# A change to a kernel

A Trainium2 kernel in raw Bass. Each change is traced through the code before it is run; then its result is given, and at the end why.

## The inputs

The reference program's inputs, by name, type and shape:

~~~text
x: float32 [16, 128, 128]
cond_256: float32 [16, 32]
fside_BxS_0: float32 [16, 128]
L0_cond_norm_w: float32 [128, 32]
L0_cond_up_w: float32 [1024, 128]
L0_cond_down_w: float32 [128, 512]
L1_cond_W_t1: float32 [128, 32]
L1_cond_b_t1: float32 [128]
L1_cond_W_t2: float32 [128, 128]
L1_cond_b_t2: float32 [128]
L1_cond_W_c: float32 [768, 128]
L1_cond_b_c: float32 [768]
L1_cond_W_qkv: float32 [384, 128]
L1_cond_b_qkv: float32 [384]
L1_cond_W_o: float32 [128, 128]
L1_cond_b_o: float32 [128]
L1_cond_W_f1: float32 [512, 128]
L1_cond_b_f1: float32 [512]
L1_cond_W_f2: float32 [128, 512]
L1_cond_b_f2: float32 [128]
L2_cond_weight: float32 [128]
L2_cond_bias: float32 [128]
L2_cond_lin_w: float32 [128, 32]
L2_cond_lin_b: float32 [128]
L3_cond_Wd: float32 [128, 128]
L3_cond_bd: float32 [128]
L3_cond_Wu: float32 [128, 128]
L3_cond_bu: float32 [128]
L3_cond_Wdd: float32 [16384, 32]
L3_cond_bdd: float32 [16384]
L3_cond_Wdu: float32 [16384, 32]
L3_cond_bdu: float32 [16384]
~~~

## The kernel

This version passes the check below. Parts that the changes do not touch are left out, as marked.

~~~python
from contextlib import ExitStack
import concourse.bass as bass
from concourse import mybir
ALU = mybir.AluOpType
ACT = mybir.ActivationFunctionType
F32 = mybir.dt.float32
BF16 = mybir.dt.bfloat16
F16 = mybir.dt.float16
AX_X = mybir.AxisListType.X
B = 16
P = 128
D = 128
FF = 512
NF = FF // D
CD = 32
NH = 16
DH = D // NH
# ... lines 18 to 23 stand in the diff
NPROD = 6
NROW = NPROD * DH
NROWM = NROW + 3
HB = NH // 2
# ... lines 28 to 32 left out
ROUND32 = 12582912.0
SM_SCALE = float(DH) ** -0.5
# ... lines 35 to 42 stand in the diff
def build_program(nc, t_in, out):
    ctx = ExitStack()
    with ctx:
# ... lines 46 to 50 left out
        s_banks = ctx.enter_context(nc.psum_tensor("s_banks", [P, 2, 512], F32))
        st_banks = ctx.enter_context(nc.psum_tensor("st_banks", [P, 2, 512], F32))
        bank7 = ctx.enter_context(nc.psum_tensor("bank7", [P, 512], F32))
        bk = [bank[0][:, :], bank[1][:, :], bank[2][:, :], s_banks[:, 0, :], s_banks[:, 1, :],
              st_banks[:, 0, :], st_banks[:, 1, :], bank7[:, :]]
        bk16 = [b.bitcast(F16) for b in bk]
        bkb = [b.bitcast(BF16) for b in bk]
        ident = sb("ident", [P, P])
# ... lines 59 to 63 left out
        wt = sb("wt", [P, NW])
# ... lines 65 to 70 left out
        condT = sb("condT", [P, B])
# ... lines 72 to 76 left out
        z1 = sb("z1", [P, 3, B])
        z2 = sb("z2", [P, 3, B])
        tanb = sb("tanb", [P, B])
        cvec = sb("cvec", [P, 6, B])
        boa1 = sb("boa1", [P, B])
        bfa2 = sb("bfa2", [P, B])
# ... lines 83 to 86 left out
        wdd_nat = sb("wdd_nat", [P, D * CD])
        wdu_nat = sb("wdu_nat", [P, D * CD])
        wdd_t = sb("wdd_t", [P, D * CD])
        wdu_t = wdd_nat
        hl_blocks = sb("hl_blocks", [P, 4, B])
# ... lines 92 to 97 left out
        x2 = sb("x2", [P, B, D])
# ... lines 99 to 115 left out
        xn = sb("xn", [P, D])
# ... lines 117 to 132 left out
        h2T = sb("h2T", [P, 2, D])
        g2T = sb("g2T", [P, 2, FF])
        fT = sb("fT", [P, D])
        x3 = sb("x3", [P, 2, D])
# ... lines 137 to 146 left out
        names = """ld_up ld_down ld_w ld_vec ld_cond ld_wdd ld_wdu ld_bias out_written ident_ready const_ready
# ... lines 148 to 152 left out
            hq_ready hqTp_done hqT_ready y_done x1_ready bn1_ready agg_ready var_ready rstd1_ready shift_ready
            xn_ready h1Tp_done h1T_ready qkv_done qk_ready split_part split_ready dup_ready kp_done qp_done kst_ready
            qst_ready s_done max_ready max_part m_ready q2_done q2_ready st_done probs_ready pv_done den_ready o_ready
            op_done oT_ready yp_done yT_ready y2_done x2_ready bn2_ready agg2_ready var2_ready rstd2_ready
            xn2_ready h2Tp_done h2T_ready f1_done g2_ready f2_done fT_ready f3_done x3_ready bn3_ready
            mv3_ready ve3_ready rstd3_ready xn3_ready xn3T_done outT_ready wnow_ready dn_done dT_ready up_done
            fin_ready pool_began stack_ready""".split()
        s = {n: sem(n) for n in names}
        s_x = [sem(f"ld_x{g}") for g in range(B // GROUP)]
# ... lines 162 to 175 stand in the diff
            return min(t + 1, B) if isinstance(t, int) else t + 1
        def col(ap, t):
            return ap[:, t] if isinstance(t, int) else ap[:, bass.ds(t, 1)]
        def tile(ap, t):
            return ap[:, t, :] if isinstance(t, int) else ap[:, bass.ds(t, 1), :].rearrange("p o d -> p (o d)")
        def pcol(ap, t):
            return ap[:, t:t + 1] if isinstance(t, int) else ap[:, bass.ds(t, 1)]
        def vec(r, n=1):
            return wt[:, VEC + r:VEC + r + n]
        block = ctx.enter_context(nc.Block())
        @block.sync
        def _(sp):
# ... lines 188 to 197 left out
            sp.dma_start(nat3(QKV, 3), rows(t_in["L1_cond_W_qkv"])).then_inc(s["ld_w"], 16)
            sp.dma_start(nat[:, WO:WO + D], t_in["L1_cond_W_o"]).then_inc(s["ld_w"], 16)
# ... lines 200 to 226 left out
        def _(pool):
            pool.memset(ident[:, :], 0.0).then_inc(s["const_ready"], 1)
# ... lines 229 to 233 left out
            pool.memset(stack[:, :, :, :, :], 0.0).then_inc(s["stack_ready"], 1)
            pool.memset(hl_blocks[:, :, :], 0.0).then_inc(s["stack_ready"], 1)
            pool.wait_ge(s["stack_ready"], 2)
            pool.memset(stack[:, :, 1, :, NROW:NROWM], 1.0).then_inc(s["stack_ready"], 1)
            pool.memset(vaug[:, :, :, :], 1.0).then_inc(s["stack_ready"], 1)
# ... lines 239 to 242 left out
            def quantise(t, lo):
                if on(t, lo, 2):
                    u = t - 2
                    i = (lo - 2) % 2
                    upto(pool, "hqTp_done", u - 1)
                    pool.wait_ge(s["qs_ready"], u + 1)
                    pool.sem_inc(s["pool_began"], 1)
# ... lines 250 to 275 stand in the diff
                pool.tensor_tensor(rstd[:, c], vtmp[:, 4, c], neghalf[:, c], ALU.pow).then_inc(s["rstd2_ready"], 1)
            def adapter(t, lo):
                if on(t, lo, 5):
                    i = (lo - 5) % 2
                    u = t - 5
                    pool.wait_ge(s["dw_ready"], 8)
# ... lines 282 to 284 left out
                    pool.tensor_tensor(wd_now[:, i, :], tile(wd_b, u), wd_base[:, :], ALU.add).then_inc(s["wnow_ready"], 1)
                    pool.tensor_tensor(wu_now[:, i, :], tile(wu_b, u), wu_base[:, :], ALU.add).then_inc(s["wnow_ready"], 1)
# ... lines 287 to 294 left out
        def _(pe):
            pe.wait_ge(s["ident_ready"], 1)
            def turn(b, c0, n=4, rows=P):
                for j in range(n):
                    mm = pe.transpose(bk[b][:, j * D:j * D + rows], nat[0:rows, c0 + j * D:c0 + (j + 1) * D],
                                      ident[0:rows, 0:rows])
                mm.then_inc(s["natT_done"], 1)
            pe.wait_ge(s["ld_cond"], 16 * 4)
            pe.transpose(bk[3][:, 0:B], cond4[:, :, :].rearrange("b q h -> b (q h)"), ident[0:B, 0:B])
            for j, w in enumerate((wt1_nat, normw_nat, linw_nat)):
                mm = pe.transpose(bk[3][0:CD, (j + 1) * D:(j + 2) * D], w[:, :], ident[:, :])
            mm.then_inc(s["small_done"], 1)
            pe.wait_ge(s["ld_up"], 16)
            turn(0, 0)
            turn(1, 512)
            pe.wait_ge(s["small_ready"], 2)
            for j in (1, 0, 2):
                mm = pe.matmul(bk[4][:, j * B:(j + 1) * B], small[:, j, :], condT[0:CD, :], start=True, stop=True)
            mm.then_inc(s["vec1_done"], 1)
# ... lines 314 to 336 stand in the diff
                    pe.wait_ge(s["hT_ready"], u + 1)
                    if lo - 2 >= 2:
                        pe.wait_ge(s["hid_ready"], u - 1)
                    for j in (1, 0):
                        mm = pe.matmul(bk[(1, 3)[j] + i], hT[:, i, :], wt[:, UP + j * FF:UP + (j + 1) * FF],
                                       start=True, stop=True)
                    mm.then_inc(s["u_done"], 1)
                if on(t, lo, 0):
                    pe.wait_ge(s["h0_ready"], t + 1)
                    upto(pe, "hT_ready", t)
                    pe.transpose(bk[0][:, 0:P], h0[:, lo % 2, :], ident[:, :]).then_inc(s["hTp_done"], 1)
# ... lines 348 to 353 stand in the diff
                                       start=(c == 0), stop=(c == NF - 1))
                    mm.then_inc(s["y_done"], 1)
# ... lines 356 to 390 stand in the diff
                for j in range(8):
                    mm = pe.matmul(bk[DW_BANK[n]][:, j * 64:(j + 1) * 64],
                                   w[:, :].rearrange("p (a l) -> p l a", l=32)[:, 8 * k + j, :], blocks,
                                   start=True, stop=True)
                mm.then_inc(s["dw_done"], 1)
# ... lines 396 to 399 left out
            def values(u, slot, hf):
                pe.wait_ge(s["probs_ready"], 2 * u + hf + 1)
                v = vaug[:, slot, :, :].rearrange("p h w -> p (h w)")
                for j, c, ch in heads(hf):
                    w = slice((2 * ch + j) * VW, (2 * ch + j) * VW + VN)
                    mm = pe.matmul(bk[7][:, w], probs[:, hf, j, c, :], v[:, w], start=True, stop=True)
                mm.then_inc(s["pv_done"], 1)
            def rows_of(j, n):
                return slice(ROW * j, ROW * j + n)
            def stacked(b, i, which, done):
                for c in range(NCH):
                    mm = pe.transpose(bkb[b][:, c * P:(c + 1) * P],
                                      stack[:, i, which, 2 * c:2 * c + 2, :].rearrange("p h r -> p (h r)"), identb[:, :])
                mm.then_inc(s[done], 1)
            def plain_scores(u, i, hf):
                upto(pe, "max_ready", 2 * u + hf)
                for j, c, ch in heads(hf):
                    r = rows_of(j, NROW)
                    mm = pe.matmul(s_banks[:, j, c * P:(c + 1) * P], qst[r, ch, :], kst[r, i, ch, :],
                                   start=True, stop=True)
                mm.then_inc(s["s_done"], 1)
            def turned_scores(u, i, hf):
                upto(pe, "probs_ready", 2 * u + hf)
                for j, c, ch in heads(hf):
                    r = rows_of(j, NROWM)
                    mm = pe.matmul(st_banks[:, j, c * P:(c + 1) * P], kst[r, i, ch, :], qst2[r, ch, :],
                                   start=True, stop=True)
# ... lines 427 to 432 stand in the diff
                    stacked(1, (lo - 2) % 4, 0, "qp_done")
                if on(t, lo, 0):
                    pe.wait_ge(s["xn_ready"], t + 1)
                    if lo >= 4:
                        pe.wait_ge(s["x2_ready"], t - 3)
                    pe.transpose(bk[0][:, 0:P], xn[:, :], ident[:, :]).then_inc(s["h1Tp_done"], 1)
# ... lines 439 to 446 stand in the diff
                    pe.wait_ge(s["m_ready"], b + 1)
                    pe.wait_ge(s["kst_ready"], min(t - 1, B) if isinstance(t, int) else t - 1)
                    stacked(2, (lo - 3) % 4, 0, "q2_done")
                if on(t, lo, 0):
                    pe.wait_ge(s["h1T_ready"], t + 1)
                    if lo == 1:
                        pe.wait_ge(s["qk_ready"], 2)
# ... lines 454 to 481 stand in the diff
                if on(t, lo, 3):
                    if lo == 3:
                        pe.wait_ge(s["dw_ready"], 4)
                    pe.wait_ge(s["q2_ready"], b + 1)
                    turned_scores(b, (lo - 3) % 2, 0)
                if on(t, lo, 4):
                    pe.wait_ge(s["yT_ready"], c + 1)
# ... lines 489 to 511 stand in the diff
                    u, i = t - 6, (lo - 6) % 2
# ... lines 513 to 515 left out
                if on(t, lo, 1):
# ... lines 517 to 520 left out
                    for c in range(NF):
                        mm = pe.matmul(bk[1 + i][:, c * P:(c + 1) * P], wt[:, WF1 + c * D:WF1 + (c + 1) * D], h2T[:, i, :],
                                       start=True, stop=True)
                    mm.then_inc(s["f1_done"], 1)
# ... lines 525 to 536 stand in the diff
                    upto(pe, "outT_ready", u)
                    pe.transpose(bk[5][:, 0:P], xn3[:, i, :], ident[:, :]).then_inc(s["xn3T_done"], 1)
                if on(t, lo, 6):
                    u, i = t - 6, (lo - 6) % 2
                    pe.wait_ge(s["dT_ready"], u + 1)
# ... lines 542 to 548 stand in the diff
            act.dma_start(normw_nat[:, :], t_in["L0_cond_norm_w"]).then_inc(s["ld_cond"], 16)
            act.dma_start(wt1_nat[:, :], t_in["L1_cond_W_t1"]).then_inc(s["ld_cond"], 16)
# ... lines 551 to 564 stand in the diff
                    act.wait_ge(s["rinv_ready"], t // GROUP + 1 if isinstance(t, int) else B // GROUP)
                    if lo >= 2:
                        act.wait_ge(s["hTp_done"], t - 1)
                    act.activation(h0[:, lo % 2, :], tile(x, t), ACT.Copy, scale=pcol(rinv, t)).then_inc(s["h0_ready"], 1)
# ... lines 569 to 572 left out
                if on(t, lo, 0):
                    act.wait_ge(s["hTp_done"], t + 1)
                    act.activation(hT[:, lo % 2, :], bk[0][:, 0:P], ACT.Copy, scale=pcol(scale0, t)).then_inc(s["hT_ready"], 1)
                if on(t, lo, 4):
# ... lines 577 to 595 stand in the diff
                k = n % 4
                act.copy(dst[:, 8 * k:8 * k + 8, :, :], bk[DW_BANK[n]].rearrange("p (l q b) -> p l q b", l=8, q=4)
                         ).then_inc(s["dw_ready"], 1)
            def attend(t, lo):
                b, c = t - 3, t - 4
                if on(t, lo, 0):
                    if lo == 0:
                        act.wait_ge(s["shift_ready"], 1)
                    if isinstance(t, int) is False or t >= STAT_PARTS[0].stop:
                        act.wait_ge(s["shift_ready"], 2)
                    upto(act, "h1Tp_done", t)
                    act.activation(xn[:, :], tile(x1, t), ACT.Identity, bias=pcol(shift, t), scale=pcol(rstd, t)
                                   ).then_inc(s["xn_ready"], 1)
                if on(t, lo, 2):
                    act.wait_ge(s["qp_done"], t - 2 + 1)
                    act.copy(qst[:, :, :].rearrange("p c k -> p (c k)"), bkb[1]).then_inc(s["qst_ready"], 1)
                if on(t, lo, 0):
                    act.wait_ge(s["h1Tp_done"], t + 1)
                    act.activation(h1T[:, :], bk[0][:, 0:P], ACT.Identity, bias=pcol(cvec[:, B1, :], t),
                                   scale=pcol(cvec[:, G1, :], t)).then_inc(s["h1T_ready"], 1)
                def exps(hf):
                    act.wait_ge(s["st_done"], 2 * b + hf + 1)
                    upto(act, "pv_done", 2 * b + hf - 1)
                    act.activation(probs[:, hf].rearrange("p j c q -> p j (c q)"), st_banks[:, :, :], ACT.Exp,
                                   scale=SM_SCALE).then_inc(s["probs_ready"], 1)
                if on(t, lo, 4):
                    act.wait_ge(s["op_done"], c + 1)
                    act.copy(oT[:, :], bk[0][:, 0:P]).then_inc(s["oT_ready"], 1)
                    act.wait_ge(s["yp_done"], c + 1)
                    act.activation(yT[:, :], bk[0][:, 0:P], ACT.Identity, bias=pcol(boa1, c),
                                   scale=pcol(cvec[:, A1, :], c)).then_inc(s["yT_ready"], 1)
                if on(t, lo, 3):
# ... lines 628 to 641 stand in the diff
                    act.wait_ge(s["dn_done"], u + 1)
# ... lines 643 to 649 stand in the diff
                    act.wait_ge(s["xn3T_done"], u + 1)
                    act.activation(outT[:, i, :], bk[5][:, 0:P], ACT.Identity, bias=pcol(c2[:, 1, :], u), scale=w2[:, :]
                                   ).then_inc(s["outT_ready"], 1)
                if on(t, lo, 1):
# ... lines 654 to 657 left out
                    for c in range(NF):
# ... lines 659 to 665 stand in the diff
            def squares(g):
                c = slice(GROUP * g, GROUP * (g + 1))
                dve.wait_ge(s_x[g], 16)
                dve.tensor_tensor(x1[:, c, :], x[:, c, :], x[:, c, :], ALU.mult).then_inc(s["ssq_ready"], 1)
                dve.wait_ge(s["ssq_ready"], 2 * g + 1)
                dve.tensor_reduce(ssq[:, 0, c], x1[:, c, :], AX_X, ALU.add).then_inc(s["ssq_ready"], 1)
                dve.wait_ge(s["ssq_ready"], 2 * g + 2)
                dve.tensor_scalar(ssq[:, 1, c], ssq[:, 0, c], 1.0 / D, 1e-6, ALU.mult, ALU.add).then_inc(s["ms_ready"], 1)
            dve.wait_ge(s["ident_ready"], 1)
            dve.tensor_copy(ident16[:, :], ident[:, :]).then_inc(s["ident16_ready"], 1)
            dve.tensor_copy(identb[:, :], ident[:, :]).then_inc(s["ident16_ready"], 1)
# ... lines 677 to 681 left out
            dve.tensor_copy(condT[:, :], bk[3][:, 0:B]).then_inc(s["small_ready"], 1)
            dve.tensor_copy(small[:, :, :].rearrange("p a d -> p (a d)"), bk[3][0:CD, D:4 * D]).then_inc(s["small_ready"], 1)
            dve.wait_ge(s["natT_done"], 1)
            dve.tensor_copy(wt[:, 0:512], bk[0]).then_inc(s["upT_ready"], 1)
            dve.wait_ge(s["vec1_done"], 1)
            dve.tensor_scalar(scale0[:, :], bk[4][:, B:2 * B], 1.0, None, ALU.add).then_inc(s["scale0_ready"], 1)
            dve.tensor_copy(z1[:, 2, :], bk[4][:, 0:B])
            dve.tensor_copy(z2[:, 1, :], bk[4][:, 2 * B:3 * B]).then_inc(s["z1_ready"], 1)
# ... lines 690 to 696 stand in the diff
            dve.tensor_scalar(down_q[:, :], down_nat[:, :], wmean[:, 2:3], ROUND32, ALU.mult, ALU.add
                              ).then_inc(s["wround_ready"], 1)
            dve.wait_ge(s["wround_ready"], 2)
# ... lines 700 to 718 stand in the diff
                dve.tensor_tensor(vtmp[:, 0, c], me, mo, ALU.add)
                dve.tensor_tensor(vtmp[:, 1, c], me, mo, ALU.subtract)
                dve.tensor_tensor(vtmp[:, 2, c], bnst[:, c, 2], bnst[:, c, 5], ALU.add).then_inc(s[agg], 1)
                dve.wait_ge(s[agg], 2 * n + 1)
                dve.tensor_scalar(negmean[:, c], vtmp[:, 0, c], -0.5, None, ALU.mult)
                dve.tensor_tensor(vtmp[:, 3, c], vtmp[:, 1, c], vtmp[:, 1, c], ALU.mult)
                dve.tensor_scalar(vtmp[:, 5, c], vtmp[:, 2, c], 1.0 / D, 1e-5, ALU.mult, ALU.add).then_inc(s[agg], 1)
                dve.wait_ge(s[agg], 2 * n + 2)
# ... lines 727 to 733 stand in the diff
                    u, i = t - 2, (lo - 2) % 2
# ... lines 735 to 737 left out
                    dve.tensor_tensor(hid[:, i, :], bk[1 + i], gate[:, i, :], ALU.mult).then_inc(s["hid_ready"], 1)
                if on(t, lo, 5):
                    u = t - 5
                    dve.wait_ge(s["y_done"], u + 1)
                    dve.scalar_tensor_tensor(out=tile(x1, u), in0=bk[6][:, 0:D], scalar=pcol(osc, u), in1=tile(x, u),
                                             op0=ALU.mult, op1=ALU.add).then_inc(s["x1_ready"], 1)
                if on(t, lo, 2):
                    u, i = t - 2, (lo - 2) % 2
                    dve.wait_ge(s["hid_ready"], u + 1)
                    dve.tensor_reduce(amax[:, i:i + 1], hid[:, i, :], AX_X, ALU.max, apply_absolute_value=True
                                      ).then_inc(s["amax_ready"], 1)
                if on(t, lo, 5):
                    u = t - 5
                    dve.wait_ge(s["x1_ready"], u + 1)
                    dve.bn_stats(tile(bnst, u), tile(x1, u)).then_inc(s["bn1_ready"], 1)
                if on(t, lo, 2):
                    u, i = t - 2, (lo - 2) % 2
                    dve.wait_ge(s["amax_ready"], u + 1)
                    dve.tensor_scalar(s127[:, i:i + 1], amax[:, i:i + 1], 1e-5, 1.0 / 127.0, ALU.max, ALU.mult
                                      ).then_inc(s["s127_ready"], 1)
                    dve.wait_ge(s["s127_ready"], u + 1)
# ... lines 759 to 769 stand in the diff
                    dve.tensor_scalar(c2[:, 0, :], tanb[:, :], vec(R_L2B), vec(R_L2W), ALU.add, ALU.mult
                                      ).then_inc(s["c2_ready"], 1)
                    dve.wait_ge(s["th1_ready"], 3)
# ... lines 773 to 788 stand in the diff
                                      ).then_inc(s["cvec_ready"], 1)
                    dve.wait_ge(s["vecT_ready"], 2)
                    dve.scalar_tensor_tensor(out=wd_base[:, :], in0=wt[:, BDD:BDD + D], scalar=0.1, in1=wt[:, WD:WD + D],
# ... lines 792 to 808 stand in the diff
                    dve.wait_ge(s["kp_done"], a + 1)
                    dve.tensor_copy(kst[:, (lo - 2) % 2].rearrange("p c k -> p (c k)"), bkb[2]).then_inc(s["kst_ready"], 1)
                if on(t, lo, 4):
                    dve.wait_ge(s["pv_done"], 2 * c + 2)
                    o_v = bk[7][:, 0:NH * VW].rearrange("p (h d) -> p h d", d=VW)
                    dve.reciprocal(rden[:, :], o_v[:, :, DH]).then_inc(s["den_ready"], 1)
                    dve.wait_ge(s["den_ready"], c + 1)
                    dve.tensor_tensor(o_tok[:, :].rearrange("p (h d) -> p h d", d=DH), o_v[:, :, 0:DH],
                                      rden[:, :].unsqueeze(2).broadcast_to([P, NH, DH]), ALU.mult).then_inc(s["o_ready"], 1)
                if on(t, lo, 3):
                    dve.wait_ge(s["q2_done"], b + 1)
                    dve.tensor_copy(qst2[:, :, :].rearrange("p c k -> p (c k)"), bkb[2]).then_inc(s["q2_ready"], 1)
                if on(t, lo, 0):
                    dve.wait_ge(s["qkv_done"], t + 1)
                    dve.tensor_tensor(qk[:, :, :].rearrange("p a d -> p (a d)"), bk[1][:, 0:2 * D], bqkv[:, 0:2 * D],
                                      ALU.add).then_inc(s["qk_ready"], 1)
# ... lines 825 to 836 left out
                    dve.tensor_tensor(tile(x2, c), bk[0][:, 0:D], tile(x1, c), ALU.add).then_inc(s["x2_ready"], 1)
# ... lines 838 to 858 left out
                if on(t, lo, 4):
                    dve.wait_ge(s["x2_ready"], c + 2)
                    dve.bn_stats(tile(bnst, c), tile(x2, c)).then_inc(s["bn2_ready"], 1)
                if on(t, lo, 2):
                    dve.wait_ge(s["max_ready"], 2 * a + 2)
# ... lines 864 to 867 left out
                    dve.wait_ge(s["max_part"], 3 * a + 2)
# ... lines 869 to 885 stand in the diff
                        dve.wait_ge(s["rstd2_ready"], 2)
                    dve.tensor_scalar(xn[:, :], tile(x2, t), pcol(negmean, t), pcol(rstd, t), ALU.add, ALU.mult
                                      ).then_inc(s["xn2_ready"], 1)
                if on(t, lo, 4):
                    u, i = t - 4, (lo - 4) % 2
                    upto(dve, "xn3T_done", u - 1)
                    dve.wait_ge(s["rstd3_ready"], u + 1)
                    dve.tensor_scalar(xn3[:, i, :], x3[:, i, :], mv3[:, i, 0:1], rstd3[:, i:i + 1], ALU.subtract, ALU.mult
                                      ).then_inc(s["xn3_ready"], 1)
# ... lines 895 to 901 stand in the diff
                    dve.wait_ge(s["bn3_ready"], u + 1)
                    dve.bn_aggr(mv3[:, i, :], st3[:, i, :]).then_inc(s["mv3_ready"], 1)
                    dve.wait_ge(s["mv3_ready"], u + 1)
                    dve.tensor_scalar(ve3[:, i:i + 1], mv3[:, i, 1:2], 1e-5, None, ALU.add).then_inc(s["ve3_ready"], 1)
                if on(t, lo, 6):
# ... lines 907 to 913 stand in the diff
        'L1_cond_b_f2', 'L2_cond_weight', 'L2_cond_bias', 'L2_cond_lin_w', 'L2_cond_lin_b', 'L3_cond_Wd',
# ... lines 915 to 930 left out
~~~

## The check

Each version is built for the chip and then run in the instruction-level simulator with its race detector on. The run must end, and the outputs must be finite and agree with the reference within bounds. A version can fail by a data race, a semaphore race, a deadlock, NaN or inf, wrong values, a read of memory that it has not written, or a refusal by the build. The simulator fills memory that was never written with NaN and refuses most reads of bytes that still belong to an earlier tile.

## Change 1, to the kernel above

~~~diff
--- before.py
+++ after.py
@@ -18,6 +18,7 @@
 GROUP = 4
 FAST = (8, 4)
 DEEP = (8, 4)
+AHEAD = 2
 WIDE = (4, 4)
 ROW = 64
 NCH = NH // 2
@@ -35,8 +36,8 @@
 UP, QKV, WO, WF1, WF2 = 0, 1024, 1408, 1536, 2048
 WC, WT2, WD, WU, BDD, BDU, VEC = 2560, 3328, 3456, 3584, 3712, 3840, 3968
 NW = 4096
-DW_BANK = (3, 4, 5, 6, 3, 4, 1, 2)
-STAT_PARTS = (slice(0, 12), slice(12, B))
+DW_BANK = (3, 5, 6, 7, 6, 7, 5, 6)
+STAT_PARTS = (slice(0, B // 2), slice(B // 2, B))
 R_FSIDE, R_BT1, R_BT2, R_BC, R_BO, R_BF1, R_BF2, R_L2W, R_L2B, R_LINB, R_BD, NVEC = (
     0, 16, 17, 18, 24, 25, 29, 30, 31, 32, 33, 34)
 G1, B1, G2, B2, A1, A2 = range(6)
@@ -162,14 +163,18 @@
         def upto(eng, name, n):
             if not isinstance(n, int) or n > 0:
                 eng.wait_ge(s[name], n)
-        def pipeline(eng, step, lag, first, unroll):
-            for t in range(first):
+        def pipeline(eng, step, lag, first, unroll, begun=0, then=None):
+            for t in range(begun, first):
                 step(t, t)
             with eng.Fori(0, (B - first) // unroll) as turn:
                 for i in range(unroll):
                     step(turn * unroll + (first + i), first + i)
             for t in range(B, B + lag):
                 step(t, t)
+                if then and t >= B + AHEAD:
+                    then(t - B - AHEAD, t - B - AHEAD)
+        def at(t, *steps):
+            return isinstance(t, int) and t in steps
         def on(t, lo, lag):
             return lo >= lag and not (isinstance(t, int) and t - lag >= B)
         def counted(t):
@@ -250,26 +255,30 @@
                     pool.tensor_scalar(hq[:, i, :], hid[:, i, :], qs[:, i:i + 1], ROUND16, ALU.mult, ALU.add
                                        ).then_inc(s["hq_ready"], 1)
             pipeline(pool, quantise, 2, *FAST)
-            for n, c in enumerate(STAT_PARTS):
+            def attention_norm(n):
+                c = STAT_PARTS[n]
                 pool.wait_ge(s["var_ready"], n + 1)
                 pool.tensor_tensor(rstd[:, c], vtmp[:, 4, c], neghalf[:, c], ALU.pow).then_inc(s["rstd1_ready"], 1)
                 pool.wait_ge(s["rstd1_ready"], n + 1)
                 pool.tensor_tensor(shift[:, c], negmean[:, c], rstd[:, c], ALU.mult).then_inc(s["shift_ready"], 1)
+            attention_norm(0)
             def duplicate(t, lo):
+                if at(t, 3):
+                    attention_norm(1)
                 if on(t, lo, 0):
                     i = lo % 4
                     pool.wait_ge(s["split_ready"], t + 1)
                     pool.sem_inc(s["pool_began"], 1)
                     q, k = stack32[:, i, 0], stack32[:, i, 1]
                     w = DH // 2
-                    def at(a, n):
+                    def piece(a, n):
                         return a[:, :, n * w:(n + 1) * w]
                     def twice(a, n):
-                        return at(a, n).unsqueeze(2).broadcast_to([P, NH, 2, w])
+                        return piece(a, n).unsqueeze(2).broadcast_to([P, NH, 2, w])
                     pool.tensor_copy(q[:, :, 3 * w:7 * w].rearrange("p h (r c) -> p h r c", r=2)[:, :, :, 0:w], twice(q, 0))
-                    pool.tensor_copy(at(q, 1), at(q, 4))
+                    pool.tensor_copy(piece(q, 1), piece(q, 4))
                     pool.tensor_copy(k[:, :, w:3 * w].rearrange("p h (r c) -> p h r c", r=2), twice(k, 0))
-                    pool.tensor_copy(at(k, 3), at(k, 4)).then_inc(s["dup_ready"], 1)
+                    pool.tensor_copy(piece(k, 3), piece(k, 4)).then_inc(s["dup_ready"], 1)
             pipeline(pool, duplicate, 0, *WIDE)
             for n, c in enumerate(STAT_PARTS):
                 pool.wait_ge(s["var2_ready"], n + 1)
@@ -314,23 +323,14 @@
             pe.wait_ge(s["dsum_ready"], 1)
             pe.wait_ge(s["const_ready"], 3)
             pe.matmul(bk[2][:, 0:1], ones[:, :], wmean[:, 0:1], start=True, stop=True).then_inc(s["dtot_done"], 1)
-            pe.wait_ge(s["ld_w"], 16 * 7)
-            turn(6, 1024)
-            turn(7, 1536)
-            pe.wait_ge(s["small_ready"], 2)
-            turn(3, 2048)
             pe.wait_ge(s["down16_ready"], 1)
             pe.wait_ge(s["ident16_ready"], 2)
             for c in range(NF):
                 mm = pe.transpose(bk16[5][:, c * D:(c + 1) * D], down_t16[:, c * D:(c + 1) * D], ident16[:, :])
             mm.then_inc(s["downT_done"], 1)
+            pe.wait_ge(s["upT_ready"], 2)
             pe.wait_ge(s["wmean_ready"], 1)
-            turn(2, 2560)
             pe.wait_ge(s["z1_ready"], 1)
-            turn(4, 3072)
-            pe.wait_ge(s["upT_ready"], 2)
-            pe.wait_ge(s["downT_ready"], 1)
-            pe.wait_ge(s["wts_ready"], 5)
             def mlp_a(t, lo):
                 if on(t, lo, 2):
                     u, i = t - 2, (lo - 2) % 2
@@ -348,6 +348,9 @@
                 if on(t, lo, 5):
                     u, i = t - 5, (lo - 5) % 2
                     pe.wait_ge(s["hqT_ready"], u + 1)
+                    if lo == 5:
+                        pe.wait_ge(s["downT_ready"], 1)
+                        pe.wait_ge(s["wts_ready"], 4)
                     upto(pe, "x1_ready", u)
                     for c in range(NF):
                         mm = pe.matmul(bk[6][:, 0:D], hqT[:, i, c * D:(c + 1) * D], down_wT[:, c, :],
@@ -356,35 +359,35 @@
                 if on(t, lo, 4):
                     u, i = t - 4, (lo - 4) % 2
                     pe.wait_ge(s["hq_ready"], u + 1)
+                    if lo == 4:
+                        pe.wait_ge(s["downT_ready"], 1)
                     upto(pe, "hqT_ready", u)
                     for c in range(NF):
                         mm = pe.transpose(bk16[5][:, c * D:(c + 1) * D], hq[:, i, c * D:(c + 1) * D], ident16[:, :])
                     mm.then_inc(s["hqTp_done"], 1)
-                if isinstance(t, int) and t == B:
+                if at(t, 0):
+                    pe.wait_ge(s["ld_w"], 16 * 7)
+                if at(t, 0, 1, 2, 3, 4):
+                    upto(pe, "wts_ready", t - 1)
+                    turn((7, 6)[t % 2], 1024 + 512 * t)
+                if at(t, 5):
                     pe.wait_ge(s["ld_vec"], 16 * 14)
+                    pe.wait_ge(s["wts_ready"], 5)
                     turn(7, WC + 1024, 3)
                     pe.transpose(bk[7][:, 3 * D:3 * D + NVEC], nat[0:NVEC, VEC:VEC + D], ident[0:NVEC, 0:NVEC]
                                  ).then_inc(s["natT_done"], 1)
-                if isinstance(t, int) and t == B + 2:
-                    pe.wait_ge(s["hT_ready"], B)
+                if at(t, 7):
+                    pe.wait_ge(s["vecT_ready"], 2)
                     pe.wait_ge(s["s1_ready"], 1)
-                    pe.matmul(bk[0][:, 0:B], wt[:, WT2:WT2 + D], z1[:, 2, :], start=True, stop=True
+                    pe.matmul(bk[7][:, 0:B], wt[:, WT2:WT2 + D], z1[:, 2, :], start=True, stop=True
                               ).then_inc(s["vec2_done"], 1)
-                if isinstance(t, int) and t == B + 3:
-                    pe.wait_ge(s["vecT_ready"], 2)
+                if at(t, B + 1):
+                    pe.wait_ge(s["z2_ready"], 1)
                     pe.wait_ge(s["s2_ready"], 1)
                     for j in range(6):
                         mm = pe.matmul(bk[7][:, j * B:(j + 1) * B], wt[:, WC + j * D:WC + (j + 1) * D], z2[:, 2, :],
                                        start=True, stop=True)
                     mm.then_inc(s["cvec_done"], 1)
-            pipeline(pe, mlp_a, 5, *FAST)
-            pe.wait_ge(s["hid_ready"], B)
-            pe.wait_ge(s["x1_ready"], B)
-            pe.wait_ge(s["hqT_ready"], B)
-            pe.wait_ge(s["z2_ready"], 1)
-            pe.wait_ge(s["cvec_ready"], 1)
-            pe.wait_ge(s["hl_ready"], 1)
-            pe.wait_ge(s["wddt_ready"], 1)
             blocks = hl_blocks[:, :, :].rearrange("p q b -> p (q b)")
             def adapter_weights(n):
                 w, k = (wdd_t, wdu_t)[n // 4], n % 4
@@ -427,6 +430,16 @@
                 mm.then_inc(s["st_done"], 1)
             def attend(t, lo):
                 a, b, c = t - 2, t - 3, t - 4
+                if at(t, 0):
+                    pe.wait_ge(s["hT_ready"], B)
+                    pe.wait_ge(s["hid_ready"], B)
+                if at(t, 1):
+                    pe.wait_ge(s["hl_ready"], 1)
+                    pe.wait_ge(s["wddt_ready"], 1)
+                    pe.wait_ge(s["hqT_ready"], B)
+                if at(t, 2):
+                    pe.wait_ge(s["x1_ready"], B)
+                    pe.wait_ge(s["cvec_ready"], 1)
                 if on(t, lo, 2):
                     pe.wait_ge(s["dup_ready"], a + 1)
                     pe.wait_ge(s["qk_ready"], 2 * min(t, B) if isinstance(t, int) else 2 * t)
@@ -439,8 +452,8 @@
                 if on(t, lo, 2):
                     upto(pe, "q2_ready", min(t - 3, B) if isinstance(t, int) else t - 3)
                     stacked(2, (lo - 2) % 4, 1, "kp_done")
-                if lo < 2:
-                    adapter_weights(2 * lo)
+                if at(t, 1, 2):
+                    adapter_weights(2 * t - 2)
                 if on(t, lo, 4):
                     values(c, lo % 4, 1)
                 if on(t, lo, 3):
@@ -454,28 +467,16 @@
                     upto(pe, "qst_ready", t - 1)
                     pe.matmul(bk[1][:, 0:3 * D], h1T[:, :], wt[:, QKV:QKV + 3 * D], start=True, stop=True
                               ).then_inc(s["qkv_done"], 1)
-                if isinstance(t, int) and t == B + 2:
-                    pe.wait_ge(s["max_ready"], 2 * B)
-                    pe.wait_ge(s["wddt_ready"], 2)
-                    adapter_weights(4)
-                if isinstance(t, int) and t == B + 3:
-                    pe.wait_ge(s["qst_ready"], B)
-                    adapter_weights(6)
                 if on(t, lo, 4):
                     pe.wait_ge(s["o_ready"], c + 1)
                     pe.wait_ge(s["h1T_ready"], counted(t))
                     pe.transpose(bk[0][:, 0:P], o_tok[:, :], ident[:, :]).then_inc(s["op_done"], 1)
                 if on(t, lo, 2):
                     if lo == 2:
-                        pe.wait_ge(s["dw_ready"], 2)
+                        pe.wait_ge(s["dw_ready"], 1)
                     pe.wait_ge(s["kst_ready"], a + 1)
                     pe.wait_ge(s["qst_ready"], a + 1)
                     plain_scores(a, (lo - 2) % 2, 0)
-                if isinstance(t, int) and t == B + 2:
-                    adapter_weights(5)
-                if isinstance(t, int) and t == B + 3:
-                    pe.wait_ge(s["q2_ready"], B)
-                    adapter_weights(7)
                 if on(t, lo, 4):
                     pe.wait_ge(s["oT_ready"], c + 1)
                     pe.matmul(bk[0][:, 0:P], wt[:, WO:WO + D], oT[:, :], start=True, stop=True).then_inc(s["yp_done"], 1)
@@ -489,23 +490,38 @@
                     pe.transpose(bk[0][:, 0:P], yT[:, :], ident[:, :]).then_inc(s["y2_done"], 1)
                 if on(t, lo, 2):
                     plain_scores(a, (lo - 2) % 2, 1)
-                if lo < 2:
-                    adapter_weights(2 * lo + 1)
+                if at(t, 1, 2):
+                    adapter_weights(2 * t - 1)
                 if on(t, lo, 3):
                     turned_scores(b, (lo - 3) % 2, 1)
                     upto(pe, "o_ready", b)
                     values(b, (lo - 3) % 4, 0)
-            pipeline(pe, attend, 4, *WIDE)
-            pe.wait_ge(s["probs_ready"], 2 * B)
-            pe.wait_ge(s["x2_ready"], B + 1)
-            pe.wait_ge(s["dw_ready"], 8)
             def mlp_c(t, lo):
+                if at(t, 0):
+                    pe.wait_ge(s["max_ready"], 2 * B)
+                if at(t, 1):
+                    pe.wait_ge(s["qst_ready"], B)
+                    pe.wait_ge(s["probs_ready"], 2 * B)
+                    pe.wait_ge(s["wddt_ready"], 2)
+                if at(t, 2):
+                    pe.wait_ge(s["q2_ready"], B)
+                    pe.wait_ge(s["o_ready"], B)
+                if at(t, 3):
+                    pe.wait_ge(s["x2_ready"], B + 1)
+                if at(t, 4):
+                    pe.wait_ge(s["dw_ready"], 5)
+                if at(t, 5):
+                    pe.wait_ge(s["dw_ready"], 7)
+                if at(t, 6):
+                    pe.wait_ge(s["dw_ready"], 8)
+                if at(t, 1, 2, 3, 4):
+                    adapter_weights(t + 3)
                 if on(t, lo, 3):
                     u, i = t - 3, (lo - 3) % 2
                     pe.wait_ge(s["g2_ready"], u + 1)
                     upto(pe, "fT_ready", u)
                     for c in range(NF):
-                        mm = pe.matmul(bk[3][:, 0:P], wt[:, WF2 + c * D:WF2 + (c + 1) * D], g2T[:, i, c * P:(c + 1) * P],
+                        mm = pe.matmul(bk[4][:, 0:P], wt[:, WF2 + c * D:WF2 + (c + 1) * D], g2T[:, i, c * P:(c + 1) * P],
                                        start=(c == 0), stop=(c == NF - 1))
                     mm.then_inc(s["f2_done"], 1)
                 if on(t, lo, 6):
@@ -525,12 +541,12 @@
                 if on(t, lo, 0):
                     pe.wait_ge(s["xn2_ready"], t + 1)
                     upto(pe, "h2T_ready", t)
-                    pe.transpose(bk[0][:, 0:P], xn[:, :], ident[:, :]).then_inc(s["h2Tp_done"], 1)
+                    pe.transpose(bk[3][:, 0:P], xn[:, :], ident[:, :]).then_inc(s["h2Tp_done"], 1)
                 if on(t, lo, 3):
                     u = t - 3
                     pe.wait_ge(s["fT_ready"], u + 1)
                     upto(pe, "x3_ready", u)
-                    pe.transpose(bk[4][:, 0:P], fT[:, :], ident[:, :]).then_inc(s["f3_done"], 1)
+                    pe.transpose(bk[0][:, 0:P], fT[:, :], ident[:, :]).then_inc(s["f3_done"], 1)
                 if on(t, lo, 5):
                     u, i = t - 5, (lo - 5) % 2
                     pe.wait_ge(s["xn3_ready"], u + 1)
@@ -542,7 +558,9 @@
                     upto(pe, "fin_ready", u)
                     pe.matmul(bk[7][:, 0:D], dT[:, :], wu_now[:, i, :], start=True, stop=False)
                     pe.matmul(bk[7][:, 0:D], outT[:, i, :], ident[:, :], start=False, stop=True).then_inc(s["up_done"], 1)
-            pipeline(pe, mlp_c, 6, *DEEP)
+            pipeline(pe, mlp_a, 5, *FAST, then=attend)
+            pipeline(pe, attend, 4, *WIDE, begun=5 - AHEAD, then=mlp_c)
+            pipeline(pe, mlp_c, 6, *DEEP, begun=4 - AHEAD)
         @block.scalar
         def _(act):
             act.dma_start(cond4[:, :, :], t_in["cond_256"].unsqueeze(1).broadcast_to([B, 4, CD])).then_inc(s["ld_cond"], 16)
@@ -551,14 +569,8 @@
             act.dma_start(linw_nat[:, :], t_in["L2_cond_lin_w"]).then_inc(s["ld_cond"], 16)
             act.wait_ge(s["natT_done"], 2)
             act.copy(wt[:, 512:1024], bk[1]).then_inc(s["upT_ready"], 1)
-            act.wait_ge(s["natT_done"], 4)
-            act.copy(wt[:, 1536:2048], bk[7]).then_inc(s["wts_ready"], 1)
-            act.wait_ge(s["natT_done"], 5)
-            act.copy(wt[:, 2048:2560], bk[3]).then_inc(s["wts_ready"], 1)
             act.wait_ge(s["downT_done"], 1)
             act.copy(down_wT[:, :, :].rearrange("p c d -> p (c d)"), bk16[5][:, 0:FF]).then_inc(s["downT_ready"], 1)
-            act.wait_ge(s["natT_done"], 6)
-            act.copy(wt[:, 2560:3072], bk[2]).then_inc(s["wts_ready"], 1)
             act.wait_ge(s["scale0_ready"], 1)
             def mlp_a(t, lo):
                 if on(t, lo, 0):
@@ -577,19 +589,21 @@
                     i = (lo - 4) % 2
                     act.wait_ge(s["hqTp_done"], t - 4 + 1)
                     act.activation(hqT[:, i, :], bk16[5][:, 0:FF], ACT.Copy, bias=-ROUND16).then_inc(s["hqT_ready"], 1)
-                if isinstance(t, int) and t == B:
+                if at(t, 0, 1, 2, 3, 4):
+                    act.wait_ge(s["natT_done"], t + 3)
+                    act.copy(wt[:, 1024 + 512 * t:1536 + 512 * t], bk[(7, 6)[t % 2]]).then_inc(s["wts_ready"], 1)
+                if at(t, 5):
                     act.wait_ge(s["natT_done"], 9)
                     act.copy(wt[:, VEC:VEC + NVEC], bk[7][:, 384:384 + NVEC]).then_inc(s["vecT_ready"], 1)
                     act.copy(wt[:, 3584:3968], bk[7][:, 0:384]).then_inc(s["vecT_ready"], 1)
-                if isinstance(t, int) and t == B + 1:
+                if at(t, 6):
                     act.wait_ge(s["z1_ready"], 3)
                     act.wait_ge(s["vecT_ready"], 1)
                     act.activation(z1[:, 1, :], z1[:, 0, :], ACT.Tanh, scale=0.5).then_inc(s["th1_ready"], 1)
                     act.activation(tanb[:, :], z2[:, 1, :], ACT.Tanh, bias=vec(R_LINB)).then_inc(s["th1_ready"], 1)
-                if isinstance(t, int) and t == B + 2:
+                if at(t, B):
                     act.wait_ge(s["z2_ready"], 1)
                     act.activation(z2[:, 1, :], z2[:, 0, :], ACT.Tanh, scale=0.5).then_inc(s["th2_ready"], 1)
-            pipeline(act, mlp_a, 4, *FAST)
             def adapter_out(n):
                 act.wait_ge(s["dw_done"], n + 1)
                 dst = (wd_b, wu_b)[n // 4][:, :, :].rearrange("p b (q l) -> p l q b", q=4)
@@ -628,14 +642,14 @@
                     exps(0)
                 if on(t, lo, 3):
                     exps(1)
-                for n in {0: (0,), 1: (1, 2), 2: (3,), B + 2: (4, 5), B + 3: (6, 7)}.get(t if isinstance(t, int) else None, ()):
-                    adapter_out(n)
-            pipeline(act, attend, 4, *WIDE)
+                if at(t, 1, 2):
+                    adapter_out(2 * t - 2)
+                    adapter_out(2 * t - 1)
             def mlp_c(t, lo):
                 if on(t, lo, 3):
                     u = t - 3
                     act.wait_ge(s["f2_done"], u + 1)
-                    act.activation(fT[:, :], bk[3][:, 0:P], ACT.Identity, bias=pcol(bfa2, u),
+                    act.activation(fT[:, :], bk[4][:, 0:P], ACT.Identity, bias=pcol(bfa2, u),
                                    scale=pcol(cvec[:, A2, :], u)).then_inc(s["fT_ready"], 1)
                 if on(t, lo, 6):
                     u = t - 6
@@ -643,7 +657,7 @@
                     act.activation(dT[:, :], bk[6][:, 0:P], ACT.Relu, bias=vec(R_BD)).then_inc(s["dT_ready"], 1)
                 if on(t, lo, 0):
                     act.wait_ge(s["h2Tp_done"], t + 1)
-                    act.activation(h2T[:, lo % 2, :], bk[0][:, 0:P], ACT.Identity, bias=pcol(cvec[:, B2, :], t),
+                    act.activation(h2T[:, lo % 2, :], bk[3][:, 0:P], ACT.Identity, bias=pcol(cvec[:, B2, :], t),
                                    scale=pcol(cvec[:, G2, :], t)).then_inc(s["h2T_ready"], 1)
                 if on(t, lo, 5):
                     u, i = t - 5, (lo - 5) % 2
@@ -659,7 +673,11 @@
                         a = act.activation(g2T[:, i, c * P:(c + 1) * P], bk[1 + i][:, c * P:(c + 1) * P],
                                            ACT.Gelu_apprx_tanh, bias=vec(R_BF1 + c))
                     a.then_inc(s["g2_ready"], 1)
-            pipeline(act, mlp_c, 6, *DEEP)
+                if at(t, 2, 3, 4, 5):
+                    adapter_out(t + 2)
+            pipeline(act, mlp_a, 4, *FAST, then=attend)
+            pipeline(act, attend, 4, *WIDE, begun=4 - AHEAD, then=mlp_c)
+            pipeline(act, mlp_c, 6, *DEEP, begun=4 - AHEAD)
         @block.vector
         def _(dve):
             dve.sem_inc(s["x2_ready"], 1)
@@ -690,7 +708,6 @@
             dve.wait_ge(s["dtot_done"], 1)
             dve.tensor_scalar(wmean[:, 1:2], bk[2][:, 0:1], 1.0 / (D * FF), 1e-5, ALU.mult, ALU.max
                               ).then_inc(s["wmean_ready"], 1)
-            squares(1)
             dve.wait_ge(s["wmean_ready"], 1)
             dve.reciprocal(wmean[:, 2:3], wmean[:, 1:2]).then_inc(s["wround_ready"], 1)
             dve.wait_ge(s["wround_ready"], 1)
@@ -700,19 +717,6 @@
             dve.tensor_scalar(down_nat[:, :], down_q[:, :], -ROUND32, 1.0, ALU.add, ALU.min).then_inc(s["wround_ready"], 1)
             dve.wait_ge(s["wround_ready"], 3)
             dve.tensor_scalar(down_t16[:, :], down_nat[:, :], -1.0, None, ALU.max).then_inc(s["down16_ready"], 1)
-            squares(2)
-            dve.wait_ge(s["natT_done"], 3)
-            dve.tensor_copy(wt[:, 1024:1536], bk[6]).then_inc(s["wts_ready"], 1)
-            squares(3)
-            dve.wait_ge(s["natT_done"], 7)
-            dve.tensor_copy(wt[:, 3072:3584], bk[4]).then_inc(s["wts_ready"], 1)
-            dve.wait_ge(s["stack_ready"], 4)
-            for q in range(4):
-                r = slice(CD * q, CD * q + CD)
-                d = dve.tensor_scalar(hl_blocks[r, q, :], condT[r, :], 0.1, None, ALU.mult)
-            d.then_inc(s["hl_ready"], 1)
-            dve.wait_ge(s["ld_wdd"], 16)
-            dve.transpose(wdd_t[:, :], wdd_nat[:, :]).then_inc(s["wddt_ready"], 1)
             def aggregate(n, agg, var):
                 c = STAT_PARTS[n]
                 me, mo = bnst[:, c, 1], bnst[:, c, 4]
@@ -727,7 +731,12 @@
                 dve.scalar_tensor_tensor(out=vtmp[:, 4, c], in0=vtmp[:, 3, c], scalar=0.25, in1=vtmp[:, 5, c],
                                          op0=ALU.mult, op1=ALU.add).then_inc(s[var], 1)
             def mlp_a(t, lo):
-                if isinstance(t, int) and t == B + 1:
+                if at(t, 0):
+                    squares(1)
+                if at(t, 1):
+                    squares(2)
+                    squares(3)
+                if at(t, B):
                     dve.wait_ge(s["bn1_ready"], STAT_PARTS[0].stop)
                     aggregate(0, "agg_ready", "var_ready")
                 if on(t, lo, 2):
@@ -759,11 +768,17 @@
                     dve.reciprocal(qs[:, i:i + 1], s127[:, i:i + 1]).then_inc(s["qs_ready"], 1)
                     dve.tensor_scalar(pcol(osc, u), s127[:, i:i + 1], wmean[:, 1:2], None, ALU.mult
                                       ).then_inc(s["osc_ready"], 1)
-                if isinstance(t, int) and t == B:
+                if at(t, 3):
+                    dve.wait_ge(s["stack_ready"], 4)
+                    for q in range(4):
+                        r = slice(CD * q, CD * q + CD)
+                        d = dve.tensor_scalar(hl_blocks[r, q, :], condT[r, :], 0.1, None, ALU.mult)
+                    d.then_inc(s["hl_ready"], 1)
+                if at(t, 6):
                     dve.wait_ge(s["vecT_ready"], 1)
                     dve.tensor_scalar(z1[:, 0, :], z1[:, 2, :], vec(R_BT1), None, ALU.add).then_inc(s["z1_ready"], 1)
                     dve.tensor_scalar(w2[:, :], vec(R_L2W), vec(R_L2W), None, ALU.mult).then_inc(s["z1_ready"], 1)
-                if isinstance(t, int) and t == B + 1:
+                if at(t, 7):
                     dve.wait_ge(s["th1_ready"], 2)
                     dve.scalar_tensor_tensor(out=z1[:, 2, :], in0=z1[:, 1, :], scalar=1.0, in1=z1[:, 0, :],
                                              op0=ALU.add, op1=ALU.mult).then_inc(s["th1_ready"], 1)
@@ -773,16 +788,17 @@
                     dve.tensor_scalar(z1[:, 2, :], z1[:, 2, :], 0.5, None, ALU.mult).then_inc(s["s1_ready"], 1)
                     dve.wait_ge(s["c2_ready"], 1)
                     dve.tensor_scalar(c2[:, 1, :], c2[:, 0, :], vec(R_L2B), None, ALU.add).then_inc(s["c2_ready"], 1)
-                if isinstance(t, int) and t == B + 2:
+                if at(t, B):
                     dve.wait_ge(s["vec2_done"], 1)
-                    dve.scalar_tensor_tensor(out=z2[:, 0, :], in0=bk[0][:, 0:B], scalar=vec(R_BT2), in1=vec(R_FSIDE, B),
+                    dve.scalar_tensor_tensor(out=z2[:, 0, :], in0=bk[7][:, 0:B], scalar=vec(R_BT2), in1=vec(R_FSIDE, B),
                                              op0=ALU.add, op1=ALU.add).then_inc(s["z2_ready"], 1)
+                if at(t, B + 1):
                     dve.wait_ge(s["th2_ready"], 1)
                     dve.scalar_tensor_tensor(out=z2[:, 2, :], in0=z2[:, 1, :], scalar=1.0, in1=z2[:, 0, :],
                                              op0=ALU.add, op1=ALU.mult).then_inc(s["th2_ready"], 1)
                     dve.wait_ge(s["th2_ready"], 2)
                     dve.tensor_scalar(z2[:, 2, :], z2[:, 2, :], 0.5, None, ALU.mult).then_inc(s["s2_ready"], 1)
-                if isinstance(t, int) and t == B + 3:
+                if at(t, B + 2):
                     dve.wait_ge(s["cvec_done"], 1)
                     dve.tensor_tensor(cvec[:, :, :], bk[7][:, 0:6 * B].rearrange("p (j b) -> p j b", b=B),
                                       vec(R_BC, 6).unsqueeze(2).broadcast_to([P, 6, B]), ALU.add
@@ -792,17 +808,23 @@
                                              op0=ALU.mult, op1=ALU.add).then_inc(s["base_ready"], 1)
                     dve.scalar_tensor_tensor(out=wu_base[:, :], in0=wt[:, BDU:BDU + D], scalar=0.1, in1=wt[:, WU:WU + D],
                                              op0=ALU.mult, op1=ALU.add).then_inc(s["base_ready"], 1)
-                if isinstance(t, int) and t == B + 4:
                     dve.wait_ge(s["cvec_ready"], 1)
                     dve.tensor_scalar(boa1[:, :], cvec[:, A1, :], vec(R_BO), None, ALU.mult).then_inc(s["aux_ready"], 1)
                     dve.tensor_scalar(bfa2[:, :], cvec[:, A2, :], vec(R_BF2), None, ALU.mult).then_inc(s["aux_ready"], 1)
-            pipeline(dve, mlp_a, 5, *FAST)
-            dve.wait_ge(s["bn1_ready"], B)
-            aggregate(1, "agg_ready", "var_ready")
-            dve.wait_ge(s["ld_bias"], 32)
+                half = D * CD // 2
+                if at(t, B + 3):
+                    dve.wait_ge(s["ld_wdd"], 16)
+                    dve.transpose(wdd_t[:, 0:half], wdd_nat[:, 0:half])
+                if at(t, B + 4):
+                    dve.transpose(wdd_t[:, half:], wdd_nat[:, half:]).then_inc(s["wddt_ready"], 1)
             def attend(t, lo):
                 a, b, c = t - 2, t - 3, t - 4
-                if isinstance(t, int) and t == B:
+                if at(t, 0):
+                    dve.wait_ge(s["ld_bias"], 32)
+                if at(t, 3):
+                    dve.wait_ge(s["bn1_ready"], B)
+                    aggregate(1, "agg_ready", "var_ready")
+                if at(t, B):
                     dve.wait_ge(s["bn2_ready"], STAT_PARTS[0].stop)
                     aggregate(0, "agg2_ready", "var2_ready")
                 if on(t, lo, 2):
@@ -869,17 +891,18 @@
                     dve.tensor_copy(m[1], nmr[:, :]).then_inc(s["max_part"], 1)
                     dve.wait_ge(s["max_part"], 3 * a + 3)
                     dve.tensor_tensor(m[2], nmr[:, :], m[1], ALU.subtract).then_inc(s["m_ready"], 1)
-                if isinstance(t, int) and t == B:
+                if at(t, B):
                     dve.wait_ge(s["ld_wdu"], 16)
                     dve.wait_ge(s["wddt_ready"], 1)
                     dve.transpose(wdu_t[:, 0:D * CD // 2], wdu_nat[:, 0:D * CD // 2])
-                if isinstance(t, int) and t == B + 1:
+                if at(t, B + 1):
                     dve.transpose(wdu_t[:, D * CD // 2:], wdu_nat[:, D * CD // 2:]).then_inc(s["wddt_ready"], 1)
-            pipeline(dve, attend, 4, *WIDE)
-            dve.wait_ge(s["bn2_ready"], B)
-            aggregate(1, "agg2_ready", "var2_ready")
-            dve.wait_ge(s["rstd2_ready"], 1)
             def mlp_c(t, lo):
+                if at(t, 0):
+                    dve.wait_ge(s["rstd2_ready"], 1)
+                if at(t, 3):
+                    dve.wait_ge(s["bn2_ready"], B)
+                    aggregate(1, "agg2_ready", "var2_ready")
                 if on(t, lo, 0):
                     upto(dve, "h2Tp_done", t)
                     if isinstance(t, int) is False or t >= STAT_PARTS[0].stop:
@@ -895,7 +918,7 @@
                 if on(t, lo, 3):
                     u, i = t - 3, (lo - 3) % 2
                     dve.wait_ge(s["f3_done"], u + 1)
-                    dve.tensor_tensor(x3[:, i, :], bk[4][:, 0:D], tile(x2, u), ALU.add).then_inc(s["x3_ready"], 1)
+                    dve.tensor_tensor(x3[:, i, :], bk[0][:, 0:D], tile(x2, u), ALU.add).then_inc(s["x3_ready"], 1)
                     dve.wait_ge(s["x3_ready"], u + 1)
                     dve.bn_stats(st3[:, i, :], x3[:, i, :]).then_inc(s["bn3_ready"], 1)
                     dve.wait_ge(s["rstd2_ready"], 1)
@@ -907,7 +930,9 @@
                     u = t - 6
                     dve.wait_ge(s["up_done"], u + 1)
                     dve.tensor_tensor(tile(x, u), bk[7][:, 0:D], bu_row[:, :], ALU.add).then_inc(s["fin_ready"], 1)
-            pipeline(dve, mlp_c, 6, *DEEP)
+            pipeline(dve, mlp_a, 5, *FAST, then=attend)
+            pipeline(dve, attend, 4, *WIDE, begun=5 - AHEAD, then=mlp_c)
+            pipeline(dve, mlp_c, 6, *DEEP, begun=4 - AHEAD)
 _INS = ['x', 'cond_256', 'fside_BxS_0', 'L0_cond_norm_w', 'L0_cond_up_w', 'L0_cond_down_w', 'L1_cond_W_t1',
         'L1_cond_b_t1', 'L1_cond_W_t2', 'L1_cond_b_t2', 'L1_cond_W_c', 'L1_cond_b_c', 'L1_cond_W_qkv',
         'L1_cond_b_qkv', 'L1_cond_W_o', 'L1_cond_b_o', 'L1_cond_W_f1', 'L1_cond_b_f1', 'L1_cond_W_f2',
~~~

### Trace

1. Hunks in order.
- Constants: AHEAD = 2, DW_BANK = (3,5,6,7,6,7,5,6), STAT_PARTS split 8/8.
- `pipeline` gains `begun` and `then`; new helper `at`.
- Pool: `attention_norm(0)` after quantise, `attention_norm(1)` at duplicate step 3; the inner `at` becomes `piece`.
- PE preamble loses five turns and several waits. `mlp_a` takes the turns at steps 0 to 5 (banks 7/6), the vec2 matmul at 7 (bank 7) and cvec at 17.
- PE `attend`: entry waits at steps 0, 1, 2; adapter weights 0..3 at steps 1, 2.
- PE `mlp_c`: entry waits, adapter weights 4..7 at steps 1..4; f2 to bank 4, h2T to bank 3, f3 to bank 0.
- ACT: evacuations move into `mlp_a`; adapter_out moves; banks follow.
- DVE: squares, hl_blocks, vector work, cvec, both wdd_t halves and the aggregates move into steps.
- All three engines chain mlp_a, attend and mlp_c.

2. Chaining arithmetic. On PE and DVE, `mlp_a` has lag 5, so t = 16..20. `then(t - B - AHEAD, ...)` gives attend(0) after step 18, attend(1) after 19 and attend(2) after 20; `begun=5 - AHEAD` = 3 resumes. ACT has lag 4: attend(0), attend(1), then begun 2. For `mlp_c` all three run 0 and 1 inside attend 18 and 19, begun 2. No step is lost or repeated.

3. Preamble turns. Before the pipeline natT_done = 2. PE steps 0..4 raise it to 3..7, and ACT waits `natT_done, t + 3`, which matches. `upto(pe, "wts_ready", t - 1)`: turn 2 into bank 7 waits wts_ready 1, the evacuation of turn 0. Does y on bank 6 collide with turn 3? `pe.wait_ge(s["wts_ready"], 4)` at lo 5 closes it. Step 5 waits wts 5 and raises natT_done to 8, then 9; ACT waits 9. Column ranges 1024 + 512t run to 3584, and the last turn starts at WC+1024 = 3584. Correct.

4. Vector chain. Step 7 on PE waits vecT_ready 2 (ACT step 5) and s1_ready (DVE step 7). DVE 7 needs u_done 6 and y_done 3, both issued earlier in PE step 7. z2 is read from bank 7 at DVE 16 after vec2_done; PE 17 waits z2_ready and s2_ready before overwriting bank 7. Closed.

5. Squares and scratch. squares(1) runs at DVE step 0, 2 and 3 at step 1. The first real x1 write comes at step 5, on the same engine and after the reductions' semaphores. ACT h0 for t = 4 needs rinv group 2, from squares(1). No cycle among the printed lines.

6. Statistics. aggregate(0) at DVE step 16 waits bn1_ready 8; steps up to 15 have issued 11. Pool's attention_norm(0) waits var_ready 1. aggregate(1) is at DVE attend(3), after u = 15. Pool takes it at duplicate(3), and ACT first needs shift_ready 2 at loop step 4. Closed.

7. Early attend(0): who orders cvec before its reader? The old PE code had `pe.wait_ge(s["cvec_ready"], 1)` ahead of the whole attend pipeline. It now stands under `if at(t, 2):`. The reader on ACT is `act.wait_ge(s["h1Tp_done"], t + 1)` followed by `bias=pcol(cvec[:, B1, :], t)` and `scale=pcol(cvec[:, G1, :], t)`, at t = 0. The writer is DVE step 18, `dve.tensor_tensor(cvec[:, :, :], bk[7]...)`.

8. Can another semaphore carry that order? ACT attend(0) waits shift_ready 1, which rests on Pool's quantise (last qs_ready 16, DVE step 17) and on var_ready 1 (DVE step 16). PE attend(0) waits hT_ready 16, hid_ready 16 (DVE step 17) and xn_ready 1. PE step 18 waits hqT_ready 14, x1_ready 13 (x1 of u = 12, DVE step 17) and hq_ready 15 (qs of u = 14, DVE step 16). ACT step 18 waits hqTp_done 15. The newest DVE event in any of these is from step 17; cvec is written in step 18, after x1 of u = 13. The cvec matmul itself orders only PE before DVE. The ACT lines left out between h0 and hT sit in an `mlp_a` that reaches attend(0) at t = 18, where lags up to 2 are off. So the G1/B1 column 0 read and the cvec write are unordered. DVE probably writes first in time, since ACT still has hqT and xn to run, but nothing enforces it. The architecture page of the Trainium skill says that engines run independently and meet only through semaphores.

9. attend(1) on PE waits `wddt_ready` 1. Who raises it? DVE `if at(t, B + 4):` at the end of mlp_a(20). Before that, DVE step 20 executes `dve.wait_ge(s["y_done"], u + 1)` with u = 15, so 16. PE issues the sixteenth y in mlp_a(20), but PE's order is step 19, attend(1), step 20. The wait in attend(1) therefore stands ahead of y 16. PE waits for DVE and DVE waits for PE. The other wddt_ready increment is in DVE attend(17), later still. This is a second fault, a cycle on every schedule.

10. Adapter banks, had the run gone on. n = 0 takes bank 3 after hid_ready 16; n = 1 takes bank 5 after hqT_ready 16; n = 2 takes bank 6 after x1_ready 16; n = 3 takes bank 7 after cvec_ready. Each follows the last reader. plain_scores at attend(2) waits dw_ready 1, freeing bank 3 before s_banks is written. These hold.

11. mlp_c banks. Bank 3 is taken after max_ready 32, bank 0 (f3, first at step 3) after x2_ready 17, and bank 4 likewise follows max_ready. The gate at step 1 waits qst_ready 16 for bank 1, and step 2 waits q2_ready 16 for bank 2. wdu_t aliases wdd_nat, and its transposes follow wddt_ready 1 on DVE. No further fault among the printed lines.

12. Ranking. Both faults are structural. The cvec read belongs to attend(0), with its write in DVE step 18; the cycle stops PE only at attend(1), after step 19. A detector that reports at the access meets the unordered cvec pair before everything stalls. If the detector only reported on a finished run, the cycle would be named instead. The forecast is a data race on cvec, with deadlock as the close alternative.

Verdict before the run: it fails with a data race (chance of passing: 2 in 100).

### Result

The version failed with a data race.

~~~text
RaceCondition: Single-core race (core 0)
READ(cvec) without proper synchronization with prior op WRITE(cvec) which is DVE instruction #155, but this READ is only synchronized with DVE instructions through #152.
Prior Instruction I-3223 : DVE TensorTensor wait:S[cvec_done]>=1 out=[dt.float32@cvec_set:[[96, 128], [1, 96]]] in=[dt.float32@bank7_set:[[512, 128], [1, 96]], dt.float32@wt_set+3986:[[4096, 128], [1, 6], [0, 16]]] op=AluOpType.add  update:S[cvec_ready]++1
Current Instruction I-2244 : ACT Activation wait:S[h1Tp_done]>=1 out=[dt.float32@h1T_set:[[128, 128], [1, 128]]] in=[dt.float32@bank0_set:[[512, 128], [1, 128]], dt.float32@cvec_set+16:[[96, 128], [1, 1]], dt.float32@cvec_set:[[96, 128], [1, 1]], 0] func=ActivationFunctionType.Identity  update:S[h1T_ready]++1
~~~

## Trying a fix

Steps 7 and 8 found it: I-2244 is ACT attend(0)'s `h1T` activation reading `cvec`, I-3223 the write in DVE step 18, #155 against #152. ACT needs its own `cvec_ready` wait. Step 9's cycle needs `wddt_ready` raised before DVE attend(1), so both halves move one step earlier.

~~~diff
--- before.py
+++ after.py
@@ -616,4 +616,5 @@
                     if lo == 0:
                         act.wait_ge(s["shift_ready"], 1)
+                        act.wait_ge(s["cvec_ready"], 1)
                     if isinstance(t, int) is False or t >= STAT_PARTS[0].stop:
                         act.wait_ge(s["shift_ready"], 2)
@@ -813,8 +814,8 @@
                     dve.tensor_scalar(bfa2[:, :], cvec[:, A2, :], vec(R_BF2), None, ALU.mult).then_inc(s["aux_ready"], 1)
                 half = D * CD // 2
-                if at(t, B + 3):
+                if at(t, B + 2):
                     dve.wait_ge(s["ld_wdd"], 16)
                     dve.transpose(wdd_t[:, 0:half], wdd_nat[:, 0:half])
-                if at(t, B + 4):
+                if at(t, B + 3):
                     dve.transpose(wdd_t[:, half:], wdd_nat[:, half:]).then_inc(s["wddt_ready"], 1)
             def attend(t, lo):
~~~

ACT attend(0) now waits for DVE step 18, which needs no PE step later than 18 and no ACT step later than 17, so no cycle arises. `wddt_ready` 1 now comes in DVE step 19, which needs y 15 from PE step 19, ahead of PE attend(1). Counts stay as they were. The remaining risk is a further fault in the later overlap of attend with `mlp_c`, or in a buffer that the left-out lines reuse. The printed bank orders hold, so passing is likelier than not. Chance of passing: 77 in 100.

The patched version passed the check.

The pass bears out both hunks together: the race is gone and the run ends. No run tested either hunk alone, and the patched version was not run on a chip. The patch cures the fault and keeps the chaining. The `cvec_ready` wait also stands ahead of ACT's `xn` activation, which reads no `cvec`. The transposes now stand in DVE steps 18 and 19, ahead of attend(1).

## Why change 1 failed

The deciding rule is that a read on one engine needs a semaphore path from the write on another. The Trainium skill's architecture page says the engines run in parallel and synchronise only through semaphores, so a chip could read `cvec` before it is written. Before the change, PE's `pe.wait_ge(s["cvec_ready"], 1)` ahead of the whole attend pipeline gave that path.

The second rule is that an increment must not stand behind a wait for work that its own waiter issues later. In the failing version `wddt_ready` came in DVE step 20, behind DVE attend(1), which needs `qkv_done` 2. PE issues that matmul in attend(1), after its own `wddt_ready` wait. Before the change, DVE raised `wddt_ready` ahead of `mlp_a`.

The trace in hindsight. Steps 7 and 8 decided the race, and the result settles step 8's doubt about left-out ACT lines: none of them orders the read. Step 4's `u_done` count and step 5's `rinv` source rest on left-out lines.

Step 9's cycle is borne out by the code but shown by no run, since the race ended the first one. DVE meets it even before the `y_done` 16 wait that step 9 names: attend(1) comes ahead of step 20 on DVE too. The patched version lacks the cycle. With the second transpose at `B + 3`, DVE needs only `y_done` 15 of the y matmuls, from PE step 19, which stands before attend(1).

To carry over. When a phase's first steps are chained into the previous phase's drain, list every wait that stood before the phase. For each buffer that the early steps read, find a path of order from its write to that reader, and for each that they overwrite, one from its earlier uses. Then check that the increment behind each wait does not itself sit behind a wait for work that the waiter issues later.
